# Denser late pairing, and the staging of the split edge-feature blocks through SBUF to DRAM

A Trainium2 kernel in Tile, reviewed for correctness before it was run.

## The reference

~~~python
import numpy as np
import jax
import jax.numpy as jnp
def _softmax(x, axis=-1):
    return jax.nn.softmax(x, axis=axis)
def _gelu(x):
    return jax.nn.gelu(x, approximate=True)
def _silu(x):
    return jax.nn.silu(x)
def _sigmoid(x):
    return jax.nn.sigmoid(x)
def _layernorm(x, axis=-1, eps=1e-05):
    m = jnp.mean(x, axis=axis, keepdims=True)
    v = jnp.var(x, axis=axis, keepdims=True)
    return (x - m) / jnp.sqrt(v + eps)
def _scatter_add(tgt, idx, src, axis=0):
    return tgt.at[idx].add(src)
def _segment_sum(src, seg, n):
    return jax.ops.segment_sum(src, seg, n)
kernel_name = 'mk_gnn_preln_d1_gnn_r8_4bba0d'
def setup_inputs(seed: int=0):
    np.random.seed(seed)
    _w = jnp.asarray
    def _rec_inputs():
        import jax
        import jax.numpy as jnp
        _gk = jax.random.key(seed)
        x = -0.000202 + 1 * jax.random.normal(jax.random.fold_in(_gk, 1), (12500, 128), jnp.float32)
        src = jax.random.randint(jax.random.fold_in(_gk, 2), (400000,), 0, 12500, jnp.int32)
        dst = jnp.minimum((12500 * jax.random.uniform(jax.random.fold_in(_gk, 3), (400000,)) ** 2.0).astype(jnp.int32), 99999)
        _o = jnp.argsort(dst, stable=True)
        src = src[_o]
        dst = dst[_o]
        edge_attr_20 = jax.random.uniform(jax.random.fold_in(_gk, 12), (400000, 20), jnp.float32, 0.0, 1)
        edge_weight = jax.random.uniform(jax.random.fold_in(_gk, 13), (400000,), jnp.float32, 0.0, 0.999998)
        return (x, src, dst, edge_attr_20, edge_weight)
    x, src, dst, edge_attr_20, edge_weight = _rec_inputs()
    def _L0_gnn_setup():
        import jax, jax.numpy as jnp
        import numpy as np
        from jax.scipy.special import erf
        N_NODES = 6250
        N_EDGES = 100000
        N_BASIS = 128
        N_RBF = 20
        N_FILT = 128
        def smu(x, alpha=0.01, mu=2.5):
            return ((1 + alpha) * x + (1 - alpha) * x * erf(mu * (1 - alpha) * x)) / 2
        key = jax.random.key(seed)
        ks = jax.random.split(key, 16)
        x = jax.random.normal(ks[0], (N_NODES, N_BASIS), dtype=jnp.float32)
        f_ij = jax.random.uniform(ks[1], (N_EDGES, N_RBF), dtype=jnp.float32)
        rcut_ij = jax.random.uniform(ks[2], (N_EDGES,), dtype=jnp.float32)
        idx_i = jnp.sort(jax.random.randint(ks[3], (N_EDGES,), 0, N_NODES))
        idx_j = jax.random.randint(ks[4], (N_EDGES,), 0, N_NODES)
        s = lambda n: 1.0 / np.sqrt(n)
        W_in2f = jax.random.normal(ks[5], (N_FILT, N_BASIS), dtype=jnp.float32) * s(N_BASIS)
        W_f1 = jax.random.normal(ks[6], (N_FILT, N_RBF), dtype=jnp.float32) * s(N_RBF)
        b_f1 = jnp.zeros((N_FILT,), jnp.float32)
        W_f2 = jax.random.normal(ks[7], (N_FILT, N_FILT), dtype=jnp.float32) * s(N_FILT)
        b_f2 = jnp.zeros((N_FILT,), jnp.float32)
        W_o1 = jax.random.normal(ks[8], (N_BASIS, N_FILT), dtype=jnp.float32) * s(N_FILT)
        b_o1 = jnp.zeros((N_BASIS,), jnp.float32)
        W_o2 = jax.random.normal(ks[9], (N_BASIS, N_BASIS), dtype=jnp.float32) * s(N_BASIS)
        b_o2 = jnp.zeros((N_BASIS,), jnp.float32)
        return dict(x=x, f_ij=f_ij, rcut_ij=rcut_ij, idx_i=idx_i, idx_j=idx_j, W_in2f=W_in2f, W_f1=W_f1, b_f1=b_f1, W_f2=W_f2, b_f2=b_f2, W_o1=W_o1, b_o1=b_o1, W_o2=W_o2, b_o2=b_o2)
    _L0_gnn_all = _L0_gnn_setup()
    _L0_gnn_in = {k: v for k, v in _L0_gnn_all.items() if k in ('W_in2f', 'W_f1', 'b_f1', 'W_f2', 'b_f2', 'W_o1', 'b_o1', 'W_o2', 'b_o2')}
    del _L0_gnn_all
    return {'x': x, 'src': src, 'dst': dst, 'edge_attr_20': edge_attr_20, 'edge_weight': edge_weight, 'L0_gnn_W_in2f': _L0_gnn_in['W_in2f'], 'L0_gnn_W_f1': _L0_gnn_in['W_f1'], 'L0_gnn_b_f1': _L0_gnn_in['b_f1'], 'L0_gnn_W_f2': _L0_gnn_in['W_f2'], 'L0_gnn_b_f2': _L0_gnn_in['b_f2'], 'L0_gnn_W_o1': _L0_gnn_in['W_o1'], 'L0_gnn_b_o1': _L0_gnn_in['b_o1'], 'L0_gnn_W_o2': _L0_gnn_in['W_o2'], 'L0_gnn_b_o2': _L0_gnn_in['b_o2']}
def reference(x, src, dst, edge_attr_20, edge_weight, L0_gnn_W_in2f, L0_gnn_W_f1, L0_gnn_b_f1, L0_gnn_W_f2, L0_gnn_b_f2, L0_gnn_W_o1, L0_gnn_b_o1, L0_gnn_W_o2, L0_gnn_b_o2):
    import jax
    import jax.numpy as jnp
    def _L0_gnn_ref(x, f_ij, rcut_ij, idx_i, idx_j, W_in2f, W_f1, b_f1, W_f2, b_f2, W_o1, b_o1, W_o2, b_o2):
        import jax, jax.numpy as jnp
        import numpy as np
        from jax.scipy.special import erf
        N_NODES = 6250
        N_EDGES = 100000
        N_BASIS = 128
        N_RBF = 20
        N_FILT = 128
        def smu(x, alpha=0.01, mu=2.5):
            return ((1 + alpha) * x + (1 - alpha) * x * erf(mu * (1 - alpha) * x)) / 2
        h = x @ W_in2f.T
        Wij = smu(f_ij @ W_f1.T + b_f1) @ W_f2.T + b_f2
        Wij = Wij * rcut_ij[:, None]
        x_ij = h[idx_j] * Wij
        agg = jax.ops.segment_sum(x_ij, idx_i, num_segments=h.shape[0])
        out = smu(agg @ W_o1.T + b_o1) @ W_o2.T + b_o2
        return out
    h = jnp.maximum(_layernorm(x, axis=-1), 0.0)
    x = x + _L0_gnn_ref(h, edge_attr_20, edge_weight, src, dst, L0_gnn_W_in2f, L0_gnn_W_f1, L0_gnn_b_f1, L0_gnn_W_f2, L0_gnn_b_f2, L0_gnn_W_o1, L0_gnn_b_o1, L0_gnn_W_o2, L0_gnn_b_o2)
    return x
_drawn_inputs = setup_inputs
def setup_inputs(seed=0):
    import zlib
    import numpy as np
    out = dict(_drawn_inputs(seed))
    spreads = {'L0_gnn_b_f1': (0.0, 0.1),
     'L0_gnn_b_f2': (0.0, 0.1),
     'L0_gnn_b_o1': (0.0, 0.1),
     'L0_gnn_b_o2': (0.0, 0.1)}
    factors = {}
    for name, (base, spread) in spreads.items():
        noise = np.random.default_rng([zlib.crc32(name.encode()), seed]).standard_normal(out[name].shape)
        drawn = base * np.exp(spread * noise) if base else spread * noise
        out[name] = jnp.asarray(drawn.astype(out[name].dtype))
    for name, factor in factors.items():
        out[name] = (out[name] * factor).astype(out[name].dtype)
    return out
~~~

## The kernel before

This version passed the check below.

Parts that the change does not touch are left out, as marked.

~~~python
import math
from contextlib import ExitStack
import concourse.bass as bass
import concourse.tile as tile
from concourse import mybir
from concourse._compat import with_exitstack
from concourse.masks import make_identity
F32 = mybir.dt.float32
BF = mybir.dt.bfloat16
I32 = mybir.dt.int32
F16 = mybir.dt.float16
U8 = mybir.dt.uint8
AF = mybir.ActivationFunctionType
ALU = mybir.AluOpType
AX = mybir.AxisListType
ET = mybir.EngineType
PSUM = bass.MemoryType.PSUM
P = 128
EPS = 1e-5
ALPHA, MU = 0.01, 2.5
ZS = MU * (1.0 - ALPHA) * math.sqrt(2.0)
GC = (1.0 - ALPHA) / ZS
LIN = ALPHA / GC
SUP = 8
GRP = 4
WIN = 42
PARTS = (57, 55, 54, 53, 48, 43, 33, 25, 16, 7)
CHAINS = (5, 3, 1, 1)
EVERY = 2.5, 2, 2, 2, 2, 2, 2.5, 2.5
PAIRS = 22, 45, 44, 43, 38, 39, 23, 17, 11, 0
UNPAIRED = 8
FIRST_PAIRED = 50
LATE_OF = 1, 3
LEFT_ROWS = 112
WIDER = 0.17
SENT_LAST = 2
SIGMA = 4.0
ROW = P + 1
BIG = 2047.0
ZP = 64
ROUND = 12582912.0
NOBIN_ROW = float(1 << 19)
AFTER = mybir.DependencyInfo(mybir.DependencyClass.Sync, mybir.DependencyReason.DATA)
@with_exitstack
def gnn_kernel(
    ctx: ExitStack,
    tc: tile.TileContext,
    x: bass.AP,
    src_row: bass.AP,
    src_col: bass.AP,
    dst_col: bass.AP,
    w_col: bass.AP,
    f_t: bass.AP,
    w_in_t: bass.AP,
    w_f1_t: bass.AP,
    b_f1: bass.AP,
    w_f2_t: bass.AP,
    b_f2: bass.AP,
    w_o1_t: bass.AP,
    b_o1: bass.AP,
    w_o2_t: bass.AP,
    b_o2: bass.AP,
    out: bass.AP,
):
    nc = tc.nc
    N, D = x.shape
    R, E = f_t.shape
    NT = E // P
    assert D == P and E % P == 0
    NB = (N + P - 1) // P
    LASTB = N - (NB - 1) * P
    def chunks(total, step):
        return [(a, min(step, total - a)) for a in range(0, total, step)]
    def bin_rows(t, b, n):
        return t[b * P:(b + n) * P, :].rearrange("(b p) f -> p b f", p=P)
    sups = chunks(NT, SUP)
    NS = len(sups)
    PER = SUP // GRP
    NG = (NT + GRP - 1) // GRP
    eps_of, left = [], NS
    for n in PARTS:
        n = min(n, left)
        if n:
            eps_of.append((NS - left, n))
            left -= n
    if left:
        eps_of[-1] = (eps_of[-1][0], eps_of[-1][1] + left)
    EPOCHS = len(eps_of)
    def rows_for(a, b):
        n = sum(n for _, n in eps_of[a:b])
        extra = WIDER * sum(PAIRS[a:b]) / (SUP // GRP)
        per = SUP * P * P / N
        return (n + extra) * per, SIGMA * math.sqrt((n + 2 * extra) * per)
    CAP, OFF, LIM, ZMIN, chain_of = [], [], [], [], []
    assert sum(CHAINS) == EPOCHS
    for i, n in enumerate(CHAINS):
# ... lines 97 to 102 left out
        for j, c in enumerate(caps):
            CAP.append(c)
            OFF.append(at_ + sum(caps[:j]))
            LIM.append(c + (caps[j + 1] if j + 1 < n else 0))
            chain_of.append(i)
            less = eps_of[a + j][1] * SUP * P * P / N - rows_for(a + j, a + j + 1)[1]
            ZMIN.append(max(0, math.floor(less / ZP) * ZP) if i == 0 else 0)
    FIRST = CHAINS[0]
    S = OFF[FIRST - 1] + CAP[FIRST - 1]
    assert all(o + c <= OFF[FIRST - 2] for o, c in zip(OFF[FIRST:], CAP[FIRST:]))
    Q = [c // P for c in CAP]
    ROWS = max(2 * max(Q), 3 * GRP)
    SPAN = [ROWS // q for q in Q]
    SPILL = P + int(BIG) + max(LIM)
    SPILLS = 3
    SPARE = -(-(SPILLS * SPILL + S) // S)
    assert (NB + SPARE) * S + 2 * int(BIG) < NOBIN_ROW and all(n < BIG - 1 for n in LIM)
    const = ctx.enter_context(tc.tile_pool(name="const", bufs=1))
    dram = ctx.enter_context(tc.tile_pool(name="dram", bufs=1, space=bass.MemoryType.DRAM))
    HEAD = 4
    h_dram = dram.tile([N + P, 3 * D], BF, name="h_dram")
    h_head = dram.tile([HEAD * P, 3 * D], BF, name="h_head")
    rel_dram = dram.tile([1, E], U8, name="rel_dram")
    store = dram.tile([NB + SPARE, S, ROW], F32, name="buf")
    rows_at = store.rearrange("b s r -> (b s) r")
    tab = dram.tile([N + P, D], F32, name="tab")
    NEWS = 20
    BATCH = 6
    STACK = 6 * R
    w_parts = dram.tile([2 * (STACK + 3), P], BF, name="w_parts")
    f_parts = dram.tile([STACK * (NS - NEWS), SUP * P], BF, name="f_parts")
    ident = const.tile([P, P], F32, name="ident")
    eps = const.tile([P, 1], F32, name="eps")
    nc.vector.memset(eps, EPS)
    pcol = const.tile([P, 1], F32, name="pcol")
    nc.gpsimd.iota(pcol, pattern=[[0, 1]], base=0, channel_multiplier=1,
                   allow_small_or_imprecise_dtypes=True)
    prow = const.tile([P, 1], F32, name="prow")
    late = const.tile([P, 1], F32, name="late")
    nrow = const.tile([P, 1], F32, name="nrow")
    pneg = const.tile([P, 1], F32, name="pneg")
# ... lines 144 to 149 left out
    irow = const.tile([P, P], F32, name="irow")
# ... lines 151 to 153 left out
    tri = const.tile([P, P], F16, name="tri")
    lift = const.tile([P, P], F32, name="lift")
    ones_h = const.tile([P, P], F16, name="ones_h")
    rest_h = const.tile([P, P], F16, name="rest_h")
    assert NB % 2 == 0
    twos_h = const.tile([P, P], F16, name="twos_h")
# ... lines 160 to 167 left out
    onesb = const.tile([P, P], F32, name="onesb")
    CH = 4 * P
    NC = (NT + CH - 1) // CH
    bad = const.tile([P, 5 + 2 * EPOCHS + FIRST], F32, name="bad")
    lh = const.tile([P, 2, NC], F32, name="lh")
    EARLY = eps_of[-SENT_LAST][0]
    kept_tile = EARLY * SUP
    ix_kept = const.tile([P, NT - kept_tile], I32, name="ix_kept")
    kept_rows = dram.tile([P, NT - kept_tile, ROW], F32, name="kept_rows")
    assert NB <= 256
    hi_w, lo_w = [const.tile([P, -(-NT // 4) * 4], U8, name=name) for name in ("hi_b", "lo_b")]
    hi_b, lo_b = hi_w[:, 0:NT], lo_w[:, 0:NT]
    w_sb = const.tile([P, NT], F32, name="w_sb")
    base_i = const.tile([1, NG], I32, name="base_i")
    agg = const.tile([P, NB * P], F32, name="agg")
    w_in = const.tile([P, P], F32, name="w_in")
    w_f1 = const.tile([P, P], F32, name="w_f1")
    w_f2 = const.tile([P, P], F32, name="w_f2")
    b2 = const.tile([P, 1], F32, name="b2")
    b1 = const.tile([P, 1], F32, name="b1")
    bz = const.tile([P, 1], F32, name="bz")
    mark = const.tile([P, GRP], F32, name="mark")
    w_o1 = const.tile([P, P], F32, name="w_o1")
    w_o2 = const.tile([P, P], F32, name="w_o2")
    bo2 = const.tile([P, P], F32, name="bo2")
    w1s = const.tile([P, P], BF, name="w1s")
    wls = const.tile([P, P], BF, name="wls")
    tri2 = const.tile([P, P], F16, name="tri2")
    shift = const.tile([P, 1], F32, name="shift")
    spot = const.tile([P, 2], F32, name="spot")
    falling = const.tile([P, P], F16, name="falling")
    one_h = const.tile([P, P], F16, name="one_h")
    carry = const.tile([P, NB], F16, name="carry")
    drow = const.tile([P, SPILLS * EPOCHS], F32, name="drow")
    CB = 2
    zero = const.tile([P, CB * 3 * ROW], F32, name="zero")
    cleans = [(b, n) for b, n in chunks(NB - 1, CB)] + [(NB - 1, 1)]
    def clear(k, c, engine):
# ... lines 206 to 210 left out
        for o, w in chunks(m, zero.shape[1] // n):
            out.append(engine.dma_start(rows[:, :, o:o + w], zero[:ZP, :n * w].rearrange("p (b m) -> p b m", b=n)))
        return out
    BY = 50
    x_sb = agg.rearrange("p (b d) -> p b d", d=D)
    mv = const.tile([P, NB, 2], F32, name="mv")
    rstd = const.tile([P, NB], F32, name="rstd")
    down = const.tile([P, NB], F32, name="down")
    def stats(pool, b):
        st = pool.tile([P, 6], F32, name="st")
# ... lines 221 to 225 left out
    def scaled_means(a, b):
        nc.vector.reciprocal(rstd[:, a:b], rstd[:, a:b])
        nc.vector.scalar_tensor_tensor(down[:, a:b], mv[:, a:b, 0], -1.0, rstd[:, a:b], op0=ALU.mult, op1=ALU.mult)
    def rows_of_h(b, n, xn, xt, left, hs, psum):
        def scaled(a, m):
            for j in range(a, min(n, a + m)):
# ... lines 232 to 252 left out
        def first_rest():
            nc.vector.tensor_sub(left[:, :n], kept[0][:, :n], hs[:, :n, 0, :])
        def second_copy():
            nc.scalar.activation(hs[:, :n, 1, :], left[:, :n], AF.Copy)
        def second_rest():
            nc.vector.tensor_sub(hs[:, :n, 2, :], left[:, :n], hs[:, :n, 1, :])
        def other_parts():
            second_copy()
            second_rest()
            written()
        def written():
            for to in (h_dram, h_head)[:1 + (b < HEAD)]:
                nc.sync.dma_start(to[b * P:(b + n) * P, :].rearrange("(b p) d -> p b d", p=P),
                                  hs[:, :n].rearrange("p n k d -> p n (k d)"))
        kept = [None]
        return [normed, turned, cut, product, first_part, other_parts, first_copy, first_rest,
                lambda: scaled(0, 2), lambda: scaled(2, 2), second_copy, second_rest, written]
    whole = (NB - 1) // GRP * GRP
    units = [(b, n, P) for b, n in chunks(whole - GRP, GRP)]
# ... lines 272 to 303 left out
    with tc.tile_pool(name="ld", bufs=4) as ld, \
            tc.tile_pool(name="edge", bufs=2) as edge, \
            tc.tile_pool(name="cnt", bufs=3) as cnt, \
            tc.tile_pool(name="msg", bufs=9) as msg, \
            tc.tile_pool(name="row", bufs=4) as rowp, \
            tc.tile_pool(name="ps1", bufs=1, space=PSUM) as ps1, \
            tc.manual_schedule(engines={ET.PE, ET.DVE, ET.Activation, ET.SP}):
        marks = ps1.tile([P, GRP * P], F32, name="irow_ps")
# ... lines 312 to 314 left out
        NF = 3
        fbufs = [ld.tile([P, SUP * P], F32, name=f"f{i}", bufs=1) for i in range(NF)]
        def fill(i, engine):
            engine.memset(fbufs[i], 1.0)
        FEW = 10 * SUP
        def parts_tile():
            return edge.tile([P, GRP, 3, D], BF, name="hs")
# ... lines 322 to 324 left out
        def bank(name):
            banks.append(banks.pop(0))
            return ps1.tile([P, GRP, P], F32, name=banks[-1])
        def whole_bins(to, sf, si):
            nc.vector.tensor_copy(sf, si)
            rounded(to, sf, si.bitcast(F32))
        def rounded(to, sf, between):
            nc.vector.tensor_scalar(between, sf, 1.0 / P, -(P - 1) / (2.0 * P), op0=ALU.mult, op1=ALU.add)
            nc.vector.tensor_scalar(between, between, ROUND, None, op0=ALU.add)
            nc.vector.tensor_scalar(to, between, -ROUND, None, op0=ALU.add)
        def head_of(c, bank=bank):
            a, n = c * CH, min(CH, NT - c * CH)
            s0, m = a // GRP, (n + GRP - 1) // GRP
            rw = rowp.tile([P, ROWS, ROW], F32, name="rw").rearrange("p q r -> p (q r)")
# ... lines 339 to 382 left out
            def bounded():
                most = edge.tile([1, 1], F32, name="most")
# ... lines 385 to 395 left out
        front = rowp.tile([P, ROWS, P], F32, name="se", bufs=2)
        ds, ss = front[:, 0, :FEW].bitcast(I32), front[:, 1, :FEW].bitcast(I32)
        dsf, ssf = front[:, 2, :FEW], front[:, 3, :FEW]
        met = const.tile([P, 3 * D], F16, name="met")
# ... lines 400 to 414 left out
        spare = const.tile([P, 2], F32, name="spare")
# ... lines 416 to 443 left out
        for s in range(EARLY):
            flow.append(s)
            if s >= start and (s - start) % gap == gap - 1 and rest_of:
                flow.append(rest_of.pop(0))
        flow += rest_of
        place_of = {s: i for i, s in enumerate(flow)}
# ... lines 450 to 463 left out
        for p, g in enumerate(seq):
# ... lines 465 to 468 left out
            if (since_pair >= (math.floor, math.ceil)[len(paired) % 2](EVERY[k]) and (k or p >= FIRST_PAIRED)
                    and max(seq[p - 2:p]) // PER < EARLY and g + UNPAIRED < ends_of[k]):
                paired[g] = len(paired)
                wanting.append((p, g))
                since_pair = 0
            elif wanting and p >= wanting[0][0] + 5:
# ... lines 475 to 477 left out
        LATE_END = eps_of[-1][0] * PER - 1
        late_pairs = [g for g in range(EARLY * PER + 2, LATE_END - 3) if (g - EARLY * PER) % LATE_OF[1] >= LATE_OF[1] - LATE_OF[0]]
        pair_no = {g: i for i, g in enumerate(list(paired) + late_pairs)}
        assert all(sum(epoch[g // PER] == k for g in pair_no) <= n for k, n in enumerate(PAIRS))
        more_met = down.bitcast(F16)
        assert 2 * len(pair_no) <= met.shape[1] + more_met.shape[1]
# ... lines 484 to 489 left out
        so_end = const.tile([P, NB], F16, name="so_end")
# ... lines 491 to 512 left out
        def targets(s):
            t0, nt = sups[s]
            e0, n = t0 * P, nt * P
            rb = ld.tile([P, SUP * P], U8, name="rbc", bufs=3)
# ... lines 517 to 523 left out
        def window(s):
            hw = ld.tile([P, PER, D], BF, name="hw")
# ... lines 526 to 536 left out
        def pick_part(g):
# ... lines 538 to 540 left out
            if i == 0:
                onehot[s] = edge.tile([P, SUP * P], BF, name="oh", bufs=3)
# ... lines 543 to 555 left out
        rings = [cnt.tile([P, n, NB], F16, name=f"so{i}", bufs=1) for i, n in enumerate((16, 9))]
        free = [0, 0]
        marked, doubled = {}, {}
        def ones_tile():
            return cnt.tile([P, 2 * GRP * P], F16, name="eo", bufs=2)
        def double(s, engine):
# ... lines 562 to 564 left out
            to = doubled[s] = cnt.tile([P, SUP, 2], F16, name="ed")
            of = hi_b[:, t:t + n].unsqueeze(2).to_broadcast([P, n, 2])
            if engine is nc.scalar:
                engine.activation(to[:, :n], of, AF.Copy)
            else:
                engine.tensor_copy(to[:, :n], of)
        def mark_bins(s):
            t, n = sups[s]
            eo = ones_tile()[:, :SUP * NB].rearrange("p (j b) -> p j b", b=NB)
            es = cnt.tile([P, SUP // 2, NB], F16, name="es", bufs=2)
# ... lines 575 to 581 left out
        def starts_tile():
            assert max(n for _, n in eps_of) * SUP <= GRP * P
            return cnt.tile([P, GRP * P], F32, name="hic", bufs=2)
# ... lines 585 to 591 left out
        def bins(g):
# ... lines 593 to 598 left out
            if g in first:
# ... lines 600 to 603 left out
                else:
                    begins[k] = (t, cnt.tile([P, eps_of[k][1] * SUP], F32, name=f"hic{k}", bufs=1))
# ... lines 606 to 638 left out
        def counts_bank():
            bank_of = ps1.tile([P, GRP * P], F32, name="pc")
            m = (GRP + 1) * NB
            return bank_of[:, :m].rearrange("p (j b) -> p j b", b=NB), bank_of[:, m:m + GRP + 1]
        def count(g):
# ... lines 644 to 647 left out
            pc, sl = counts_bank()
            def part(to, by, of, start=False, stop=False):
                nc.tensor.matmul(to, by, of, start=start, stop=stop, skip_group_check=True)
            if g in pair_no:
                part(pc[:, :n], tri2, own, start=True)
# ... lines 653 to 666 left out
            if g + 1 == BY:
                pt = ps1.tile([P, GRP * P], F32, name="ph")[:, :NB]
                nc.tensor.matmul(pt, ones_h, after, start=True, stop=True)
                mm = cnt.tile([P, 2], F32, name="mm")
# ... lines 671 to 674 left out
            if g in clean_by:
                k = epoch[g // PER]
                pt = ps1.tile([P, GRP * P], F32, name="ph")[:, :NB]
                nc.tensor.matmul(pt, ones_h, after, start=True, stop=True)
                mm = cnt.tile([P, 2], F32, name="mm")
# ... lines 680 to 682 left out
        def limits_of(k, after):
                bank_of = ps1.tile([P, GRP, P], F32, name="ph")
# ... lines 685 to 690 left out
                mm = cnt.tile([P, 2], F32, name="mm")
# ... lines 692 to 703 left out
        def number(g):
# ... lines 705 to 708 left out
            if s_of(g) < EARLY:
                ix = cnt.tile([P, GRP + 1], I32, name="ix", bufs=10)
# ... lines 711 to 714 left out
            if g in pair_no:
                key = cnt.tile([P, GRP], F32, name="key") if g in paired else late_keys[:, late_pairs.index(g)]
# ... lines 717 to 728 left out
        def spread_keys(g):
            kt = ps1.tile([P, GRP * P], F32, name="pt" if g in paired else "pw")
# ... lines 731 to 733 left out
        def match(g):
            kt, key = matched[g], keys_of.pop(g)
            rows_first[g] = key
            pp = edge.tile([P, 6 * P], F32, name="mt", bufs=2)
# ... lines 738 to 758 left out
        def permute(g):
            pp, ms = matched.pop(g)[1], mixed[g]
            po = ps1.tile([P, GRP * P], F32, name="pt")
# ... lines 762 to 769 left out
        def late_left(g):
            i = late_pairs.index(g) % LATE_LEFTS
            if len(late_lefts) <= i // 3:
                late_lefts.append(edge.tile([P, GRP * P], F32, name="ge"))
            o = i % 3 * (ROW + 1)
            return late_lefts[i // 3][:, o:o + ROW + 1]
        LATE_LEFTS = 6
        def take_pairs(g):
            po, ms, k = matched.pop(g), mixed[g], epoch[s_of(g)]
            lt = cnt.tile([P, ROW + 1], F32, name="lt", bufs=6) if g in paired else late_left(g)
            at_ = cnt.tile([P, 1], F32, name="lat")
# ... lines 781 to 790 left out
        def hide(g):
# ... lines 792 to 795 left out
            pu = ps1.tile([P, GRP * P], F32, name=pu_names[0])
            pu_names.append(pu_names.pop(0))
            nc.tensor.matmul(pu[:, :n], w1s if new(g) else w_f1, loaded[g // PER][0][:, o:o + n], start=True, stop=True)
            units_of[g] = pu
        def bend(g):
# ... lines 801 to 803 left out
            ge = edge.tile([P, GRP * P], F32, name="ge")
            nc.scalar.activation(ge[:, :n], units_of[g][:, :n], AF.Gelu, scale=ZS)
            hidden[g] = ge
        def smooth(g):
# ... lines 808 to 813 left out
            sm = edge.tile([P, GRP * P], F32, name="sm", bufs=3)
# ... lines 815 to 818 left out
        def gather(g):
# ... lines 820 to 824 left out
            ph = ps1.tile([P, GRP * P], F32, name="ph")
# ... lines 826 to 838 left out
        def take(g):
# ... lines 840 to 842 left out
            hg = edge.tile([P, GRP * P], F32, name="hg")
# ... lines 844 to 853 left out
        def weigh(g):
# ... lines 855 to 857 left out
            pw = ps1.tile([P, GRP * P], F32, name="pw")
# ... lines 859 to 873 left out
        def message_tile():
            return msg.tile([P, GRP, ROW], F32, name="ms")
        def pair_tile():
            return msg.tile([P, 2, 2 * ROW + 1], F32, name="ms")
        def by_tile(pairs):
            return pairs[:, :, 0:2 * ROW].rearrange("p u (a r) -> p a u r", a=2)
        def mix(g):
# ... lines 881 to 897 left out
            mt = edge.tile([P, 6 * P], F32, name="mt", bufs=2)[:, :GRP * P]
# ... lines 899 to 915 left out
        def turn(g):
# ... lines 917 to 919 left out
            pt = ps1.tile([P, GRP, P], F32, name="pt")
# ... lines 921 to 960 left out
        def scatter_rows(g, rows, ix):
                k = epoch[g // PER]
                i = nc.gpsimd.indirect_dma_start(out=rows_at, out_offset=bass.IndirectOffsetOnAxis(ap=ix, axis=0),
                                                 in_=rows, in_offset=None)
                sent[k].append(i.ins.name)
                for j in range(k + 1):
                    apart(i, f"slots{j}")
# ... lines 968 to 983 left out
        def behind_all(i, names):
            for name in names:
                tc.add_manual_dep(i.ins, name, AFTER, reason="rows of a table")
# ... lines 987 to 989 left out
        def fetched(i, k):
# ... lines 991 to 993 left out
            tc.add_to_no_dep_group("fetched", i.ins)
            after_fetch[k].append(i.ins.name)
        def cleared_rows(k, c):
            for i in clear(k, c, nc.sync):
                for j in range(EPOCHS):
                    apart(i, f"slots{j}")
                tc.add_to_no_dep_group(f"cleared{k}", i.ins)
                after_clear[k].append(i.ins.name)
        by_group = {k: eps_of[k][0] * PER + eps_of[k][1] * PER * 3 // 4 for k in range(FIRST - 1)}
        clean_by = set(by_group.values())
        rows_in, sel, pgs = {}, {}, {}
        order_of = []
        for k in range(EPOCHS):
            cs = list(range(-(-NB // SPAN[k])))
            order_of.append(cs if k < EPOCHS - 1 else cs[-1:] + cs[:-1])
        def behind(k, c, n):
            i = order_of[k].index(c) + n
            return order_of[k][i] if i < len(order_of[k]) else None
        def fetch(k, c):
# ... lines 1013 to 1016 left out
            rw = rowp.tile([P, ROWS, ROW], F32, name="rw")
# ... lines 1018 to 1020 left out
        def choose(k, c):
# ... lines 1022 to 1025 left out
            se = rowp.tile([P, ROWS, P], F32, name="se", bufs=2)
# ... lines 1027 to 1032 left out
        def add(k, b, q):
            g = b % GRP
            c, i = b // SPAN[k], b % SPAN[k]
            if q == 0 and g == 0:
                pgs[0] = bank("pg") if pu_names == ["pu"] else ps1.tile([P, GRP, P], F32, name="pg0")
# ... lines 1038 to 1044 left out
            if i == SPAN[k] - 1 or b == NB - 1:
                rows_in.pop(c), sel.pop(c)
                assert len(asked) == min(AHEAD, len(order_of[k]))
                fetch(k, behind(k, c, AHEAD))
            if g == GRP - 1 or b == NB - 1:
# ... lines 1050 to 1055 left out
                if k == EPOCHS - SENT_LAST - 1:
                    plain.append(dst)
                    if len(plain) > 1:
                        fold()
        plain = []
        def fold():
            dst = plain.pop(0)
            w = dst.shape[1]
            po = ps1.tile([P, GRP * P], F32, name=("pu", "ph")[len(folded) % 2])
            nc.tensor.matmul(po[:, :w], w_o1, dst, start=True, stop=True)
            nc.scalar.activation(dst, po[:, :w], AF.Copy)
            folded.append(w)
        folded = []
        AHEAD = 4
        def begin(k, at_once):
            asked.clear()
            ask(k, at_once)
        asked = []
        def ask(k, n):
            for c in order_of[k][len(asked):min(AHEAD, len(asked) + n)]:
                fetch(k, c)
                asked.append(c)
        def parts(upto):
            nonlocal done
# ... lines 1080 to 1087 left out
        LANDED = 9
# ... lines 1089 to 1096 left out
        LEFT = 24
# ... lines 1098 to 1112 left out
        def single_bank(name):
            return ps1.tile([P, GRP, P], F32, name=name)
        onehot[0] = edge.tile([P, SUP * P], BF, name="oh", bufs=3)
        loaded[0] = (fbufs[0], None, h_first.rearrange("p b k d -> p (b k d)"))
        pu, pw, ph, pt = [ps1.tile([P, GRP * P], F32, name=name) for name in ("pu", "pw", "ph", "pt")]
        ge, hg = [edge.tile([P, GRP * P], F32, name=name) for name in ("ge", "hg")]
        sm = edge.tile([P, GRP * P], F32, name="sm", bufs=3)
        mt = edge.tile([P, 6 * P], F32, name="mt", bufs=2)[:, :GRP * P]
        ms = message_tile()
        few = edge.tile([FEW, P], U8, name="few", bufs=1)
        rw = rowp.tile([P, ROWS, ROW], F32, name="rw")
        normed, turned, shorn, product, first_part, other_parts, first_copy, first_rest, *_ = rows_of_h(
            0, 1, *[rw[:, j * GRP:(j + 1) * GRP, 0:P] for j in range(3)], h_first,
            lambda name: {"pt": pt, "ph": ph}[name].rearrange("p (j e) -> p j e", j=GRP))
        spin = bank("pb")
        def idle(n):
# ... lines 1129 to 1226 left out
        rw = rowp.tile([P, ROWS, ROW], F32, name="rw")
        heads = rows_of_h(1, HEAD - 1, *[rw[:, j * GRP:(j + 1) * GRP, 0:P] for j in range(3)], parts_tile(), bank)
        opening = [lambda: scaled_means(1, HEAD), one["based"], heads[0], one["spread"],
                   heads[1], one["lowered"], heads[2], one["turned"], heads[3], one["written"], heads[4], one["bounded"],
                   heads[5], one["binned"], other_starts, rows_in_thirds]
# ... lines 1232 to 1251 left out
        def named(make, names):
            box = {}
            def run(name, begin):
                if begin:
                    box.update(make())
                box[name]()
            return [lambda name=name, i=i: run(name, i == 0) for i, name in enumerate(names)]
        def old_piece(a, n):
            for b, m in chunks(n, n if a + n < NB else n - 1):
# ... lines 1261 to 1264 left out
        def rows_unit(b, n):
            rw = rowp.tile([P, ROWS, ROW], F32, name="rw")
            between = rw[:, 0:GRP, 0:P]
            parts_of = rw[:, GRP:].rearrange("p q r -> p (q r)")[:, :GRP * 3 * D // 2].bitcast(BF)
            return dict(enumerate(rows_of_h(b, n, x_sb[:, b:b + n, :], between, between,
                                            parts_of.rearrange("p (n k d) -> p n k d", k=3, d=D),
                                            lambda name: single_bank({"pt": "pg0", "ph": "pg1"}[name]))))
        PIECE = 12
        timetable = []
        def due(t, f):
            timetable.append((t, len(timetable), f))
        DUE_BY = 3 * (eps_of[0][1] * PER - 13)
        due(1, one["placed"])
        due(2, one["limits"])
        LOADS, LAG = 12.0, 10
        for i, (a, n) in enumerate(chunks(NB - HEAD, PIECE)):
            due(1 + i * LOADS, lambda a=a, n=n: old_piece(HEAD + a, n))
            for b in range(n):
                due(1 + LAG + i * LOADS + b * LOADS / PIECE, lambda b=HEAD + a + b: stats(edge, b))
        known = 2 + LAG + LOADS * (NB - HEAD) / PIECE
        due(known, lambda: deviations(HEAD, NB))
        for i, f in enumerate((late_loads, later_loads, last_loads)):
            due(known + 4 * i, f)
        of_rows = chunks(NB - HEAD, GRP)
        STAGES = ((8, 0), (9, 1), (1, 3), (2, 5), (3, 8), (6, 10), (7, 12), (10, 14), (11, 16), (12, 17))
        apart_units = (DUE_BY - known - 4 - STAGES[-1][1]) / (len(of_rows) - 1)
        held = [0] * (DUE_BY + 20)
        for i, (b, n) in enumerate(of_rows):
            stages = named(lambda b=b, n=n: rows_unit(HEAD + b, n), [k for k, _ in STAGES])
            at_first_stage = known + 3 + i * apart_units
            for f, (_, t) in zip(stages, STAGES):
# ... lines 1296 to 1300 left out
        SOONER = 9
        for c in range(1, NC):
            stages = named(lambda c=c: head_of(c, lambda name: single_bank("pg0")),
                           ("fetched", "based", "spread", "lowered", "turned", "written", "binned", "placed", "limits"))
            t = 5 + (c - 1) * apart_heads
# ... lines 1306 to 1371 left out
        def stacked_weights():
            W = rowp.tile([P, ROWS, P], F32, name="se", bufs=2).rearrange("p q r -> p (q r)")
# ... lines 1374 to 1405 left out
                nc.scalar.activation(lin, ps[:, 0, :], AF.Copy)
            def first_cut(i):
                of = (w_f1, lin)[i][:few_rows]
                nc.scalar.activation(three[i][:few_rows, 0, :], of, AF.Copy)
                nc.vector.tensor_sub(r[:few_rows], of, three[i][:few_rows, 0, :])
            def second_cut(i):
                nc.scalar.activation(three[i][:few_rows, 1, :], r[:few_rows], AF.Copy)
                nc.vector.tensor_sub(three[i][:few_rows, 2, :], r[:few_rows], three[i][:few_rows, 1, :])
                rows = stacked[i][0:STACK].rearrange("(r x) f -> r x f", x=6)
                for x, k in enumerate((0, 0, 0, 1, 1, 2)):
                    nc.sync.dma_start(rows[:, x, :], three[i][:R, k, :])
                nc.sync.dma_start(stacked[i][STACK:].rearrange("(o x) f -> o x f", o=1), three[i][R:R + 1])
            def back_in(i):
                nc.sync.dma_start((w1s, wls)[i][:STACK + 3, :], stacked[i])
            return [for_pairs, rows_of_one, flipped, joined] + [lambda f=f, i=i: f(i) for i in range(2)
                                                     for f in (first_cut, second_cut, back_in)]
        HALF = SUP * P // 2
        def splitting(s0, c, h, early_one):
            m, n = R * c, sups[s0 + c - 1][1] * P
            assert c == 1 or n == SUP * P
            w = min(HALF, n - h * HALF)
            box = {}
            def asked():
                if early_one:
                    W = rowp.tile([P, ROWS, P], F32, name="se", bufs=2).rearrange("p q r -> p (q r)")
                    box["f"], flat = W[:, 0:HALF], W[:, HALF:HALF + 3 * HALF // 2].bitcast(BF)
                else:
                    box["f"] = edge.tile([P, GRP * P], F32, name="sm", bufs=3)
                    flat = parts_tile().rearrange("p n k d -> p (n k d)")
                box["p"] = flat.rearrange("p (k e) -> p k e", k=3)
                if w < HALF:
                    nc.sync.dma_start(box["f"][:m, w:], f_t[:, :HALF - w])
                e = s0 * SUP * P
                of = f_t[:, e:e + c * n].rearrange("f (s e) -> s f e", s=c)
                nc.sync.dma_start(box["f"][:m, :w], of[:, :, h * HALF:h * HALF + w])
            def high():
                nc.scalar.activation(box["p"][:m, 0, :], box["f"][:m], AF.Copy)
            def left():
                nc.vector.tensor_sub(box["f"][:m], box["f"][:m], box["p"][:m, 0, :])
            def middle():
                nc.scalar.activation(box["p"][:m, 1, :], box["f"][:m], AF.Copy)
            def low():
                nc.vector.tensor_sub(box["p"][:m, 2, :], box["f"][:m], box["p"][:m, 1, :])
            def kept_away():
                to = f_parts[(s0 - NEWS) * STACK:(s0 - NEWS + c) * STACK, h * HALF:(h + 1) * HALF]
                to = to.rearrange("(r x) e -> r x e", x=6)
                for x, k in ((0, 3), (3, 2), (5, 1)):
                    nc.sync.dma_start(to[:, x:x + k], box["p"][:m, 0:k])
            return [asked, high, left, middle, low, kept_away]
        todo = {}
        blocks = []
        for a, b in ((NEWS, EARLY), (EARLY, NS - 1), (NS - 1, NS)):
            for o, c in chunks(b - a, BATCH):
                for h in range(2):
                    blocks.append((2 * (place_of[a + o] - 3) - 12, a + o, c, h))
        blocks.sort()
        SPACE = 5
        for i in range(len(blocks) - 2, -1, -1):
            at_step, *rest_of_it = blocks[i]
            blocks[i] = (min(at_step, blocks[i + 1][0] - SPACE), *rest_of_it)
        assert blocks[0][0] >= 14 and blocks[1][0] >= 19, blocks[:4]
        for at_step, s0, c, h in blocks:
            for i, f in enumerate(splitting(s0, c, h, at_step < eps_of[1][0] * PER - 8)):
                todo.setdefault(at_step + (0, 5, 6, 7, 8, 9)[i], []).append(f)
        for i, f in enumerate(stacked_weights()):
            todo.setdefault(10 + i, []).append(f)
        k = 0
        SOON, SLACK, AHEAD_FROM = 10, 40, 44
        for p in range(len(seq)):
            g = seq[p]
            s = g // PER
            if p == (FEW // SUP - 3) * PER:
                assert not opening
            if p % PER == 0:
                load(sup_at(p // PER + 3))
            if s < EARLY:
                k = chores(g)
            else:
                lo = hi = done
            if SOON < p < SLACK:
                turn(at(p))
                send(at(p))
            if p >= SLACK:
                if by_edge(g) and g not in paired:
                    send(g)
                if at(p - 1) in paired:
                    send(at(p - 1))
                if p > SLACK and not by_edge(at(p - 1)):
                    turn(at(p - 1))
                    send(at(p - 1))
            for f in todo.pop(p, []):
                f()
            step()
            if at(p + 1) not in paired:
                number(at(p + 1))
            weigh(at(p + 1))
            if p <= AHEAD_FROM:
                gather(at(p + 1))
                take(at(p + 1))
            if at(p + 1) in paired:
                spread_keys(at(p + 1))
            parts(lo + (hi - lo) // 2)
            if at(p + 1) in paired:
                match(at(p + 1))
            mix(at(p + 1))
            if p >= AHEAD_FROM:
                gather(at(p + 2))
# ... lines 1513 to 1561 left out
            assert k == 0 or not timetable
        assert not todo and by_edge(seq[-1])
        pu_names[:] = ["pu"]
        wanted = units
        def homes():
# ... lines 1567 to 1577 left out
            for name in ("hg", "sm", "hg", "sm", "sm"):
                yield edge.tile([P, GRP * P], F32, name=name, bufs=3 if name == "sm" else 2)
            yield zero[:, 0:GRP * P]
            yield edge.tile([P, 6 * P], F32, name="mt", bufs=2)[:, :GRP * P]
        places = homes()
        rows_got = []
        def old(n):
            if n < len(wanted):
                xr = next(places).rearrange("p (b d) -> p b d", b=GRP)
                old_rows(wanted[n], xr, nc.sync)
                rows_got.append((wanted[n], xr))
        def biased(n):
            if 0 <= n < len(wanted):
# ... lines 1591 to 1605 left out
        def flag_formed():
            few_met = ps1.tile([P, GRP * P], F32, name="pc")[:, :len(pair_no)]
# ... lines 1608 to 1612 left out
            least_met = const.tile([P, 1], F32, name="least_met")
# ... lines 1614 to 1616 left out
            ends = const.tile([P, 2], F32, name="ends")
# ... lines 1618 to 1621 left out
            bs = const.tile([P, 1], F32, name="bs")
            nc.vector.tensor_reduce(bs, bad, op=ALU.add, axis=AX.X)
            pn = ps1.tile([P, GRP * P], F32, name="pc")[:, 0:1]
            nc.tensor.matmul(pn, onesb, bs, start=True, stop=True)
            nbad = const.tile([P, 1], I32, name="nbad")
# ... lines 1627 to 1639 left out
        def place_of_left(g):
# ... lines 1641 to 1643 left out
            ix = ranks[g] = cnt.tile([P, GRP + 1], I32, name="ix", bufs=10)
# ... lines 1645 to 1647 left out
        AHEAD_OF = 5
# ... lines 1649 to 1685 left out
        def third(name, i, shape):
            if i % 3 == 0:
                latest[name] = rowp.tile(shape, F32, name=name, **({"bufs": 2} if name == "se" else {}))
# ... lines 1689 to 1702 left out
        def summed_up(i):
            n, rw, se = units[i][1], thirds["rw"].pop(i), thirds["se"].pop(i)
            pg = ps1.tile([P, GRP, P], F32, name=("pg0", "pg1")[i % 2])
# ... lines 1706 to 1709 left out
        def bend_unit(i):
            w = width(units[i])
            ge = edge.tile([P, GRP * P], F32, name="ge")
            nc.scalar.activation(ge[:, :w], part_of(units[i]), AF.Gelu, scale=ZS / LIN, bias=bz)
            sm = bent_of[i] = edge.tile([P, SUP * P], BF, name="oh", bufs=3).bitcast(F32)
            engine = nc.gpsimd if units[i][1] == GRP else nc.vector
            engine.tensor_add(sm[:, :w], part_of(units[i]), ge[:, :w])
        def rest_unit(i):
            if 0 <= i < len(units):
                out_of[i] = ps1.tile([P, GRP, P], F32, name=("pu", "ph", "pw", "pt")[i % 4])
# ... lines 1720 to 1753 left out
    with tc.If(flag > 0):
        with tc.tile_pool(name="gl", bufs=1) as gl, tc.tile_pool(name="gps", bufs=1, space=PSUM) as gps:
            zt = gl.tile([P, D], F32, name="zt")
# ... lines 1757 to 1759 left out
            b2row = gl.tile([1, P], F32, name="b2row")
            nc.scalar.dma_start(b2row, b_f2)
            drop = gl.tile([P, 1], F32, name="drop")
            nc.vector.tensor_scalar(drop, pcol, float(N), None, op0=ALU.add)
            before = gl.tile([P, P], F32, name="before")
            nc.vector.tensor_scalar(before, irow, pcol, None, op0=ALU.is_lt)
            fb = gl.tile([R + 1, P], F32, name="gfb")
            nc.vector.memset(fb, 1.0)
            with tc.For_i(0, NT, 1) as t:
                nc.scalar.dma_start(fb[0:R, :], f_t[:, bass.ds(t * P, P)])
                sc_i = gl.tile([P, 1], I32, name="sc_i")
                nc.scalar.dma_start(sc_i, src_col[:, bass.ds(t, 1)])
                dc_i = gl.tile([P, 1], I32, name="dc_i")
                nc.scalar.dma_start(dc_i, dst_col[:, bass.ds(t, 1)])
                wc = gl.tile([P, 1], F32, name="wc")
                nc.scalar.dma_start(wc, w_col[:, bass.ds(t, 1)])
                h3 = gl.tile([P, 3 * D], BF, name="gh3")
# ... lines 1777 to 1779 left out
                hg = gl.tile([P, D], F32, name="ghg")
                nc.vector.tensor_add(hg, h3[:, 0:D], h3[:, D:2 * D])
                nc.vector.tensor_add(hg, hg, h3[:, 2 * D:3 * D])
                sc = gl.tile([P, 1], F32, name="gsc")
                nc.vector.tensor_copy(sc, sc_i)
                dg = gl.tile([P, P], F32, name="dg")
                nc.vector.tensor_scalar(dg, ident, sc, None, op0=ALU.mult)
                pr = gps.tile([P, P], F32, name="pr")
                nc.tensor.matmul(pr, onesb, dg, start=True, stop=True)
                sel = gl.tile([P, P], F32, name="gsel")
                nc.vector.tensor_scalar(sel, pr, sc, wc, op0=ALU.is_equal, op1=ALU.mult)
                dup = gl.tile([P, 1], F32, name="dup")
                junk = gl.tile([P, P], F32, name="junk")
                nc.vector.scalar_tensor_tensor(junk, pr, sc, before, op0=ALU.is_equal,
                                               op1=ALU.mult, accum_out=dup)
                pu = gps.tile([P, P], F32, name="gpu")
                nc.tensor.matmul(pu, w_f1[:R + 1, :], fb, start=True, stop=True)
                ge = gl.tile([P, P], F32, name="gge")
                nc.scalar.activation(ge, pu, AF.Gelu, scale=ZS)
                sm = gl.tile([P, P], F32, name="gsm")
                nc.vector.scalar_tensor_tensor(sm, pu, LIN, ge, op0=ALU.mult, op1=ALU.add)
                pw = gps.tile([P, P], F32, name="gpw")
                nc.tensor.matmul(pw, onesb[0:1], b2row, start=True, stop=False)
                nc.tensor.matmul(pw, sm, w_f2, start=False, stop=True)
                ms = gl.tile([P, P], F32, name="gms")
                nc.vector.tensor_mul(ms, pw, hg)
                pa = gps.tile([P, P], F32, name="gpa")
                nc.tensor.matmul(pa, sel, ms, start=True, stop=True)
                su = gl.tile([P, P], F32, name="gsu")
                nc.vector.tensor_copy(su, pa)
                df = gl.tile([P, 1], F32, name="df")
                nc.vector.tensor_sub(df, drop, sc)
                nc.vector.scalar_tensor_tensor(df, dup, 1.0, df, op0=ALU.min, op1=ALU.mult)
                ix = gl.tile([P, 1], I32, name="gix")
# ... lines 1814 to 1817 left out
            for b, n in chunks(NB, GRP):
                pt = gps.tile([P, GRP * P], F32, name="gpt")
                w = min(N, (b + n) * P) - b * P
                for j in range(n):
                    rows = min(P, N - (b + j) * P)
                    at = gl.tile([P, P], F32, name="gat")
# ... lines 1824 to 1826 left out
        with tc.tile_pool(name="gfin", bufs=1) as fin, tc.tile_pool(name="gfps", bufs=1, space=PSUM) as fps:
            for unit in units:
                xr, ys = fin.tile([P, GRP, P], F32, name="xr"), fin.tile([P, GRP, P], F32, name="ys")
                ge, sm = fin.tile([P, GRP * P], F32, name="fge"), fin.tile([P, GRP * P], F32, name="fsm")
                po, py = fps.tile([P, GRP * P], F32, name="gpo"), fps.tile([P, GRP, P], F32, name="gpy")
# ... lines 1832 to 1862 left out
def kernel(**inputs):
# ... lines 1864 to 1867 left out
    args = [nc.dram_tensor(k, v.shape, mybir.dt.from_np(v.dtype), kind="ExternalInput").ap()
            for k, v in arrays.items()]
    args.append(nc.dram_tensor("out_0", arrays["in_x"].shape, F32, kind="ExternalOutput").ap())
# ... lines 1871 to 1875 left out
~~~

## The change

The change pairs more of the groups whose rows are sent last: every second group of the next-to-last epoch instead of every third, with that epoch's pair budget raised to match. It also spreads the three stores that write each split feature block to `f_parts` over three consecutive steps instead of issuing them in one. This evens out the load on the sync queue, and each block is still complete before the step that loads it.

~~~diff
--- before.py
+++ after.py
@@ -26,12 +26,12 @@
 WIN = 42
 PARTS = (57, 55, 54, 53, 48, 43, 33, 25, 16, 7)
 CHAINS = (5, 3, 1, 1)
 EVERY = 2.5, 2, 2, 2, 2, 2, 2.5, 2.5
-PAIRS = 22, 45, 44, 43, 38, 39, 23, 17, 11, 0
+PAIRS = 22, 45, 44, 43, 38, 39, 23, 17, 15, 0
 UNPAIRED = 8
 FIRST_PAIRED = 50
-LATE_OF = 1, 3
+LATE_OF = 1, 2
 LEFT_ROWS = 112
 WIDER = 0.17
 SENT_LAST = 2
 SIGMA = 4.0
@@ -1445,14 +1445,13 @@
             def middle():
                 nc.scalar.activation(box["p"][:m, 1, :], box["f"][:m], AF.Copy)
             def low():
                 nc.vector.tensor_sub(box["p"][:m, 2, :], box["f"][:m], box["p"][:m, 1, :])
-            def kept_away():
+            def kept_away(x, k):
                 to = f_parts[(s0 - NEWS) * STACK:(s0 - NEWS + c) * STACK, h * HALF:(h + 1) * HALF]
                 to = to.rearrange("(r x) e -> r x e", x=6)
-                for x, k in ((0, 3), (3, 2), (5, 1)):
-                    nc.sync.dma_start(to[:, x:x + k], box["p"][:m, 0:k])
-            return [asked, high, left, middle, low, kept_away]
+                nc.sync.dma_start(to[:, x:x + k], box["p"][:m, 0:k])
+            return [asked, high, left, middle, low] + [lambda x=x, k=k: kept_away(x, k) for x, k in ((0, 3), (3, 2), (5, 1))]
         todo = {}
         blocks = []
         for a, b in ((NEWS, EARLY), (EARLY, NS - 1), (NS - 1, NS)):
             for o, c in chunks(b - a, BATCH):
@@ -1465,9 +1464,9 @@
             blocks[i] = (min(at_step, blocks[i + 1][0] - SPACE), *rest_of_it)
         assert blocks[0][0] >= 14 and blocks[1][0] >= 19, blocks[:4]
         for at_step, s0, c, h in blocks:
             for i, f in enumerate(splitting(s0, c, h, at_step < eps_of[1][0] * PER - 8)):
-                todo.setdefault(at_step + (0, 5, 6, 7, 8, 9)[i], []).append(f)
+                todo.setdefault(at_step + (0, 5, 6, 7, 8, 9, 10, 11)[i], []).append(f)
         for i, f in enumerate(stacked_weights()):
             todo.setdefault(10 + i, []).append(f)
         k = 0
         SOON, SLACK, AHEAD_FROM = 10, 40, 44
~~~

## The check

The check is the build for the chip, then a run in the instruction-level simulator with its race detector on. The run must end, and the outputs must be finite and agree with the reference within bounds. The ways it can end:

A. it passes
B. a data race: two accesses to the same memory (SBUF, PSUM or DRAM) that nothing orders, a PSUM bank conflict among them
C. a semaphore race: a wait that different increments can meet, or an increment or clear that is not ordered with a wait and can change what the wait sees
D. deadlock or hang: instructions wait on each other for ever, whether the build finds the cycle, the simulator stops, or the run times out
E. NaN or inf turns up in an output or on the way
F. wrong values: finite, but they differ from the reference by more than the check allows
G. a read of memory that was never written or still holds another tile's data, or an access out of bounds
H. the build refuses the kernel: no space, an operand or instruction that the hardware rules do not allow, or a check of the builder such as low-precision accumulation
I. the chip stops the program with an error

## The review, before the run

**Late pairs.** `EARLY*PER` is 736 and `LATE_END` is 767, so `late_pairs` scans 738 to 763. The old rule picked 9 groups. The new rule picks the odd offsets 3 to 27, which is 13, within the new budget of 15.
- `met` and `more_met` give 384 + 196 = 580 columns. At most 271 + 13 = 284 pairs need 568. The 284 columns of `few_met` fit its bank.
- `rows_for` for epoch 8 goes from about 232 to about 237 rows. Both give 256 if capacity is rounded up to `P`, as `Q = c // P` suggests.
- `late_left` still cycles over six places in two `ge` tiles. The first and last late pairs stay in sups 369 and 381.
- The size of `late_keys` is not shown. It is a small risk.

**The closures.** `lambda x=x, k=k` binds each pair correctly. The three slices `to[:, x:x + k]` and their sources are unchanged, so the data in `f_parts` is the same.

**Store before load.** A block is due at `2 * (place - 3) - 12`, and its sup is loaded 12 steps after that. The last store now falls at offset 11, so it still precedes the load in program order. The DRAM tile carries the dependency.

**Slots of the non-early blocks.** `sm` is last read by `low` at offset 8, which is unchanged. `hs` is first written by `high` at offset 5 and now last read at offset 11. Two blocks later, at 5 steps each, the next write is at 10 + 5 = 15. This is safe.

**Slots of the early blocks.** This place deserves the least trust. For `early_one`, both `f` and `p` live in one tile, `rowp.tile([P, ROWS, P], F32, name="se", bufs=2)`. Its first write is the load in `asked`, at offset 0. Its last reader was the store at offset 9 and is now the store at offset 11.

With two slots, block i+2 takes the slot of block i. `SPACE = 5` only guarantees that block i+2 starts 10 steps after block i. The old code fitted (9 < 10). The new code does not (11 > 10).

Both transfers are on `nc.sync`, and `ET.SP` is under `manual_schedule`, so SP keeps program order. The load at offset 10 would wait for a slot that is released only by a store queued behind it.

**Whether such spacing occurs.** Undisturbed chunks are 12 steps apart, giving 17, 22, 29, 34, 41 and so on. Every second gap is then 12, which is safe. The chunks for late sups 368 onward are inserted among them, and the backward pass `min(at_step, blocks[i + 1][0] - SPACE)` pushes earlier blocks together.

`start` and `gap` are not shown, but `PAIRS` hints at them. At one pair per two groups, epochs 1 to 4 each fall about six pairs short, while epoch 5 does not. That suggests 23 late sups spread over epochs 1 to 4, with `start` near 57 and `gap` near 9.

Sup 368 then has place 66 and due step 114. The pass gives ..., 53, 58, 65, 70, 75, 80, 85, 90, 95, 100, 105, 110, 115, 120. Blocks below step 106 are early.

The block at 65 issues its last store at step 76. The block at 75 issues its load into the same `se` slot at step 75. The cycle is therefore on SP alone, and 70/80 through 95/105 repeat it. Moving `start` by a few sups leaves the same run of fives, because each ordinary chunk absorbs only two steps of the ten inserted.

The early limit `eps_of[1][0] * PER - 8` was also sized for offset 9. A block at 105 used to finish at 114, where epoch 1 begins and `choose` may want `se`. It now finishes at 116.

**Other failures.** A race is unlikely, because Tile orders slot reuse and the DRAM tile. Numerics change only through which rows are paired. No new memory is read before it is written.

Chances: A 12%, B 2%, C 1%, D 76%, E 1%, F 2%, G 1%, H 4%, I 1%.

Forecast: D.

## The result

The version deadlocked.

~~~text
DeadlockException: Deadlock detected!
Tile se_6260 (needed by I-6261, InstDMACopy from kernel.py::1440) is waiting for a slot of tag 'se' (without tag= or offset=, a tile's tag is its name) of pool 'row' (bufs=2); all of that tag's slots are held by se_5392, se_5833.
If the tiles on a line above must be live at the same time, raise bufs= for their tag or give some of them another tag.
  line 1870, in kernel: with tile.TileContext(nc) as tc:
~~~

## The repair

A later version passed the same check. Against the failing version:

~~~diff
--- before.py
+++ after.py
@@ -1444,34 +1444,34 @@
                 nc.vector.tensor_sub(box["f"][:m], box["f"][:m], box["p"][:m, 0, :])
             def middle():
                 nc.scalar.activation(box["p"][:m, 1, :], box["f"][:m], AF.Copy)
             def low():
                 nc.vector.tensor_sub(box["p"][:m, 2, :], box["f"][:m], box["p"][:m, 1, :])
             def kept_away(x, k):
                 to = f_parts[(s0 - NEWS) * STACK:(s0 - NEWS + c) * STACK, h * HALF:(h + 1) * HALF]
                 to = to.rearrange("(r x) e -> r x e", x=6)
                 nc.sync.dma_start(to[:, x:x + k], box["p"][:m, 0:k])
-            return [asked, high, left, middle, low] + [lambda x=x, k=k: kept_away(x, k) for x, k in ((0, 3), (3, 2), (5, 1))]
+            return [asked, high, left, middle, low] + [lambda x=x, k=k: kept_away(x, k) for x, k in ((5, 1), (3, 2), (0, 3))]
         todo = {}
         blocks = []
         for a, b in ((NEWS, EARLY), (EARLY, NS - 1), (NS - 1, NS)):
             for o, c in chunks(b - a, BATCH):
                 for h in range(2):
                     blocks.append((2 * (place_of[a + o] - 3) - 12, a + o, c, h))
         blocks.sort()
         SPACE = 5
         for i in range(len(blocks) - 2, -1, -1):
             at_step, *rest_of_it = blocks[i]
             blocks[i] = (min(at_step, blocks[i + 1][0] - SPACE), *rest_of_it)
         assert blocks[0][0] >= 14 and blocks[1][0] >= 19, blocks[:4]
         for at_step, s0, c, h in blocks:
             for i, f in enumerate(splitting(s0, c, h, at_step < eps_of[1][0] * PER - 8)):
-                todo.setdefault(at_step + (0, 5, 6, 7, 8, 9, 10, 11)[i], []).append(f)
+                todo.setdefault(at_step + (0, 5, 6, 7, 8, 7, 9, 10)[i], []).append(f)
         for i, f in enumerate(stacked_weights()):
             todo.setdefault(10 + i, []).append(f)
         k = 0
         SOON, SLACK, AHEAD_FROM = 10, 40, 44
         for p in range(len(seq)):
             g = seq[p]
             s = g // PER
             if p == (FEW // SUP - 3) * PER:
                 assert not opening
~~~

## Which parts matter

Each of these was run through the same check:

- only the part of the repair at lines 1453 to 1453 (from `return [asked, high, left, middle, low] + [lambda x=x, k=k: kept_away(`) of the failing version: deadlocked, as before
- only the part of the repair at lines 1468 to 1468 (from `todo.setdefault(at_step + (0, 5, 6, 7, 8, 9, 10, 11)[i], []).append(f)`) of the failing version: read memory that it had not written, or went out of bounds ("RuntimeError: Attempt to read data for sbuf tensor se_1513 (id: 248) accessed memory that's partially uninitialized")

## Why

**The fault.** It is a slot cycle on tag `se`, caused by the last of the three spread stores coming too late. For an early block, `asked` takes one tile, `rowp.tile([P, ROWS, P], F32, name="se", bufs=2)`. `box["f"]` and `box["p"]` are both views of that tile. Its first write is the load in `asked` at offset 0. It is released only after its last access.

The version before issued all three stores at offset 9. The change returns them as three closures and schedules them with `(0, 5, 6, 7, 8, 9, 10, 11)[i]`, so the store `(5, 1)` comes at offset 11. Blocks stand at least `SPACE = 5` steps apart, so with two slots block i+2 may load into block i's slot as early as offset 10.

**Code order.** Call block i's start A, with both following gaps at 5. The order is:
- A + 9: store `(0, 3)` of block i.
- A + 10: store `(3, 2)` of block i, then the load of block i+2. Block i's entry was appended to `todo` first.
- A + 11: store `(5, 1)` of block i.

The holder's last use therefore stands after the waiter in the code. Both are on `nc.sync`, and `ET.SP` is among the `tc.manual_schedule` engines. The load waits for block i's slot, the slot waits for store `(5, 1)`, and that store stands behind the load on SP.

The tool message agrees. Counting back from the hunk that starts at line 1444, `kernel.py::1440` is the main load in `asked`, `nc.sync.dma_start(box["f"][:m, :w], ...)`. It waits for `se` with `bufs=2` while two earlier `se` tiles hold both slots.

**The repair.** Two lines change, and neither is enough alone.
- Line 1468 alone moves the stores to offsets 7, 9 and 10. That ended the deadlock, since the run got as far as a read error. But `(0, 3)` still comes first, so it reads `box["p"][:m, 0:3]` at offset 7, and `low` writes part 2 only at offset 8. Hence "partially uninitialized".
- Line 1453 alone reverses the store order but keeps offsets 9, 10 and 11. The last store stays at 11, and the run deadlocked as before.

Together, `(5, 1)` at 7 reads only part 0, written at 5. `(3, 2)` at 9 reads parts 0 and 1, the latter written at 7. `(0, 3)` at 10 reads all three, the last written at 8. At the tightest spacing the last store and block i+2's load share a step, and the store comes first in that step's list.

This cures the cycle, but it leaves no step to spare and leans on the append order in `todo`.

**Not involved.** `LATE_OF` and `PAIRS` keep their changed values in the version that passed. The `x=x, k=k` binding of the lambdas is also correct.

**Not settled.** The message does not say which blocks or steps collided. `start` and `gap` are not printed, and the tile numbers are not tied to trips here. That two successive gaps are 5 is inferred from last offsets 9 and 10 passing while 11 deadlocked.

## On a chip

The build raises `DeadlockException` as the `TileContext` closes, so no program reaches a chip. If the same order and waits were written by hand, the load on SP would wait for a store queued behind it, and the kernel would hang. The Trainium skill's "Debugging Trainium Hangs" lists an unsatisfiable set of dependencies or semaphore waits as a cause of hangs; no chip run is shown.

## The review in hindsight

The review was right, and it named the tag, the waiter and the cycle. The deciding step was to set the slot's reuse distance against the last reader: "The old code fitted (9 < 10). The new code does not (11 > 10)." It then noted that load and store share SP in program order, so the load "would wait for a slot that is released only by a store queued behind it". The tool message names that load's line and that tag.

It also separated the early blocks in `se` from the others in `hs`. There the first write comes only at offset 5, which leaves four steps to spare.

One part is weaker than it reads. The run "65, 70, 75, 80" and "70/80 through 95/105 repeat it" rest on `start` and `gap` values guessed from `PAIRS`. The result confirms that some early blocks stand close enough to collide, not those steps.

The worry about a block at 105 running into `choose` is not borne out at offset 10, since the repaired version keeps the limit `eps_of[1][0] * PER - 8` and passes. At offset 11 nothing shown decides it.

## What to carry to other kernels

When one step of a staged pipeline is spread over several steps, recompute the last use of each rotating tile and compare it with the offset of its first write plus slots times the minimum spacing. Here the first write is at offset 0, so two slots at spacing 5 allow a last use at step 10, issued before the load of that step, and no later, because that load and the last store share one queue kept in code order. When reordering such stores to finish sooner, check each one against the step that writes the parts it reads. Moving the times without the order turned the deadlock into an uninitialised read.
